# A change to a kernel

A Trainium2 kernel in Tile for eight cores. Each change is traced through the code before it is run; then its result is given, and at the end why.

## The inputs

From the reference program:

~~~python
kernel_name = 'mk_xattn_seq_d1_seqx_r4_04629a'
~~~

The reference program's inputs, by name, type and shape, before any split over the cores:

~~~text
x: bfloat16 [4, 1024, 256]
ctx_1024: bfloat16 [4, 77, 256]
L0_xattn_sa_ln_g: bfloat16 [256]
L0_xattn_sa_ln_b: bfloat16 [256]
L0_xattn_sa_in_w: bfloat16 [768, 256]
L0_xattn_sa_in_b: bfloat16 [768]
L0_xattn_sa_out_w: bfloat16 [256, 256]
L0_xattn_sa_out_b: bfloat16 [256]
L0_xattn_ca_q_ln_g: bfloat16 [256]
L0_xattn_ca_q_ln_b: bfloat16 [256]
L0_xattn_ca_kv_ln_g: bfloat16 [256]
L0_xattn_ca_kv_ln_b: bfloat16 [256]
L0_xattn_ca_in_w: bfloat16 [768, 256]
L0_xattn_ca_in_b: bfloat16 [768]
L0_xattn_ca_out_w: bfloat16 [256, 256]
L0_xattn_ca_out_b: bfloat16 [256]
L0_xattn_moe_ln_g: bfloat16 [256]
L0_xattn_moe_ln_b: bfloat16 [256]
L0_xattn_router_w: bfloat16 [8, 256]
L0_xattn_router_b: bfloat16 [8]
L0_xattn_e_fc1_w: bfloat16 [8, 1024, 256]
L0_xattn_e_fc1_b: bfloat16 [8, 1024]
L0_xattn_e_fc2_w: bfloat16 [8, 256, 1024]
L0_xattn_e_fc2_b: bfloat16 [8, 256]
~~~

## The kernel

This version passes the check below.

~~~python
import concourse.bass as bass
import concourse.tile as tile
from concourse import mybir
from concourse.libnrt import PhysicalAddress, get_dma_mask_from_physical, logical_to_physical_core_id
from concourse.masks import make_identity
BF = mybir.dt.bfloat16
F32 = mybir.dt.float32
U32 = mybir.dt.uint32
I32 = mybir.dt.int32
F16 = mybir.dt.float16
ACT = mybir.ActivationFunctionType
ALU = mybir.AluOpType
AX = mybir.AxisListType
P = 128
D = 256
S = 1024
OWN = 512
H = 16
NE = 8
FF = 1024
KC = 77
BLK = 64
NBLK = 24
NPAIR = NBLK // 2
SLOTS = BLK * NBLK
SAFE = 1e18
PRE = "L0_xattn_"
def input_shard_spec():
    b = ("core_a", "core_b")
    return {"x": (b, None, None), "ctx_1024": (b, None, None)}
def kernel(tc, ins, outs):
    nc = tc.nc
    w = {k[len(PRE):]: v for k, v in ins.items() if k.startswith(PRE)}
    with (
        tc.sbuf_pool(name="const", bufs=1) as cp,
        tc.sbuf_pool(name="work", bufs=2) as wp,
        tc.psum_pool(name="psum", bufs=1) as pp,
    ):
        Kernel(nc, tc, ins, w, outs[0], cp, wp, pp).run()
class SaUnit:
    def __init__(self, k, t, hq, kc):
        self.k, self.t, self.hq, self.kc = k, t, hq, kc
    def scores(self):
        k, kc = self.k, self.kc
        self.sc = k.big()
        for b in range(2):
            k.nc.tensor.matmul(self.sc[:, b, :].rearrange("p (h q) -> p h q", h=4), k.kT[:, self.hq, kc * P:(kc + 1) * P],
                               k.qM[:, self.hq, 4 * b:4 * b + 4, self.t * P:(self.t + 1) * P], start=True, stop=True)
    def exp(self):
        self.ex = self.k.wp.tile([P, 2, 512], BF, name="ex", tag="ex", bufs=4)
        self.k.nc.scalar.activation(self.ex[:], self.sc[:], ACT.Exp, scale=0.25)
    def av(self):
        k, kc, hq = self.k, self.kc, self.hq
        e = self.ex[:].rearrange("p a b -> p (a b)")
        if kc == 0:
            k.sa_acc = k.acc((P, 8, 32))
            k.nc.tensor.matmul(k.sa_acc[:].rearrange("p a b -> p (a b)"), k.zero[:, 0:P], k.zero[:, 0:256], start=True, stop=False)
        for h in range(8):
            k.nc.tensor.matmul(k.sa_acc[:, h, 0:17], e[:, h * P:(h + 1) * P], k.V[:, kc, hq * 8 + h, :], start=False, stop=kc == 7 and h == 7)
        if kc == 7:
            k.normalize(0, self.t, hq, k.sa_acc, k.a_tok)
            if hq == 1:
                k.side.append(k.chain(self.t))
class CaUnit:
    def __init__(self, k, t, hq, q2T):
        self.k, self.t, self.hq, self.q2T, self.done = k, t, hq, q2T, False
    def scores(self):
        k = self.k
        self.sc = k.big()
        f = self.sc[:].rearrange("p a b -> p (a b)")
        for h in range(8):
            k.nc.tensor.matmul(f[:KC, h * P:(h + 1) * P], k.k2M[:, self.hq, h, :], self.q2T[:, self.hq, :], start=True, stop=True)
    def exp(self):
        self.ex = self.k.wp.tile([P, 2, 512], BF, name="ex", tag="ex", bufs=4)
        self.k.nc.scalar.activation(self.ex[:KC], self.sc[:KC], ACT.Exp, scale=0.25)
    def av(self):
        k = self.k
        acc = k.misc((P, 8, 32))
        e = self.ex[:].rearrange("p a b -> p (a b)")
        for h in range(8):
            k.nc.tensor.matmul(acc[:, h, 0:17], e[:KC, h * P:(h + 1) * P], k.V2[:KC, self.hq * 8 + h, :], start=True, stop=True)
        k.normalize(1, self.t, self.hq, acc, k.a2_tok)
        self.done = True
class Kernel:
    def __init__(self, nc, tc, ins, w, out, cp, wp, pp):
        self.nc, self.tc, self.ins, self.w, self.out = nc, tc, ins, w, out
        self.cp, self.wp, self.pp = cp, wp, pp
        self.halves = pp.tile([P, 2, 256], F32, name="halves")
        self.turn = 0
        self.consts = {}
        self.accs = pp.tile([P, 2, 256], F32, name="accs")
        self.acc_turn = 0
    def big(self, shape=(P, 2, 512), dt=F32):
        return self.pp.tile(list(shape), dt, name="big", tag="big", bufs=3)
    def acc(self, shape=(P, 256)):
        self.acc_turn = 1 - self.acc_turn
        a = self.accs[:, self.acc_turn, :]
        if len(shape) == 3:
            a = a.rearrange("p (a b) -> p a b", a=shape[1])
        return a
    def misc(self, shape=(P, 256), dt=F32):
        self.turn = 1 - self.turn
        a = self.halves[:, self.turn, :]
        n = 1
        for d in shape[1:]:
            n *= d
        if dt != F32:
            a = a.bitcast(dt)
        a = a[0:shape[0], 0:n]
        if len(shape) == 3:
            a = a.rearrange("p (a b) -> p a b", a=shape[1])
        return a
    def const(self, shape, dt, name):
        if name not in self.consts:
            self.consts[name] = self.cp.tile(list(shape), dt, name=name)
        return self.consts[name]
    def run(self):
        self.load()
        E = mybir.EngineType
        with self.tc.manual_schedule(engines={E.PE, E.Activation, E.DVE, E.Pool}):
            self.start()
            self.prepare()
            self.attention()
            self.moe()
            safe = self.values()
            with self.tc.If(safe == 0, preferred_fallthrough_block=False):
                self.exact()
            self.gather()
    def load(self):
        nc, w = self.nc, self.w
        const = self.const
        ctx = self.ins["ctx_1024"]
        early = self.early = const([P, 3, 2048], BF, "early")
        self.xs = early[:, 0, :].rearrange("p (t d) -> p t d", t=8)
        self.vecE = const([3, D], BF, "vecE")
        self.vecL = const([7, D], BF, "vecL")
        self.wT = {nm: const([P, 2, 3 * D], BF, f"{nm}_wT") for nm in ("sa", "ca")}
        self.woT = {nm: const([P, 2, D], BF, f"{nm}_woT") for nm in ("sa", "ca")}
        self.bc = {}
        for nm in ("sa", "ca"):
            self.bc[nm, "v"] = const([P, D], BF, f"{nm}_vb")
            self.bc[nm, "o"] = const([P, D], BF, f"{nm}_ob")
        self.rb = const([P, NE], BF, "rb")
        self.rw = const([NE, D], BF, "rw")
        self.b1 = const([P, FF], BF, "b1")
        nc.gpsimd.memset(self.b1[:], 0.0)
        self.own = const([P, 2], F32, "own")
        nc.gpsimd.memset(self.own[:], 30000.0)
        self.b2 = const([NE, D], BF, "b2")
        self.cx = const([P, D], BF, "cx")
        self.w1T = const([P, NE, 2, FF], BF, "w1T")
        self.w2T = const([P, NE, 8, D], BF, "w2T")
        for i, k in enumerate(("sa_ln_g", "sa_ln_b")):
            nc.scalar.dma_start(out=self.vecE[i:i + 1, :], in_=w[k][:].unsqueeze(0))
        nc.scalar.dma_start(out=self.vecE[2:3, :], in_=w["sa_in_b"][0:256].unsqueeze(0))
        nc.scalar.preload_act_table_set("natural_log_exp_and_others")
        dma = nc.sync.dma_start
        self.load_x()
        nc.sync.dma_start_transpose(self.wT["sa"][:], w["sa_in_w"][:, :])
        dma(out=self.bc["sa", "v"][:], in_=w["sa_in_b"][512:768].partition_broadcast(P))
        dma(out=self.cx[:KC, :], in_=ctx[0, :, :])
        for i, k in enumerate(("ca_q_ln_g", "ca_q_ln_b", "ca_kv_ln_g", "ca_kv_ln_b", "moe_ln_g", "moe_ln_b")):
            dma(out=self.vecL[i:i + 1, :], in_=w[k][:].unsqueeze(0))
        dma(out=self.vecL[6:7, :], in_=w["ca_in_b"][0:256].unsqueeze(0))
        nc.sync.dma_start_transpose(self.wT["ca"][:], w["ca_in_w"][:, :])
        dma(out=self.bc["ca", "v"][:], in_=w["ca_in_b"][512:768].partition_broadcast(P))
        dma(out=self.bc["sa", "o"][:], in_=w["sa_out_b"][:].partition_broadcast(P))
        dma(out=self.bc["ca", "o"][:], in_=w["ca_out_b"][:].partition_broadcast(P))
        nc.sync.dma_start_transpose(self.woT["sa"][:], w["sa_out_w"][:, :])
        nc.sync.dma_start_transpose(self.woT["ca"][:], w["ca_out_w"][:, :])
        dma(out=self.rb[:], in_=w["router_b"][:].partition_broadcast(P))
        dma(out=self.rw[:], in_=w["router_w"][:, :])
        dma(out=self.b1[0:NE, :], in_=w["e_fc1_b"][:, :])
        dma(out=self.b2[:], in_=w["e_fc2_b"][:, :])
        for e in range(NE):
            nc.sync.dma_start_transpose(self.w1T[:, e], w["e_fc1_w"][e, :, :])
            nc.sync.dma_start_transpose(self.w2T[:, e], w["e_fc2_w"][e, :, :])
    def load_x(self):
        for hf in range(2):
            self.nc.sync.dma_start(out=self.xs[:, hf * 4:(hf + 1) * 4, :], in_=self.ins["x"][0, hf * 512:(hf + 1) * 512, :].rearrange("(p t) d -> p t d", p=P))
    def start(self):
        nc, const = self.nc, self.const
        pid = nc.partition_id()
        self.half = half = pid % 2
        self.ident = const([P, P], BF, "ident")
        make_identity(nc, self.ident[:])
        self.eps = const([P, 1], F32, "eps")
        nc.gpsimd.memset(self.eps[:], 1e-5)
        self.neghalf = const([P, 1], F32, "neghalf")
        nc.gpsimd.memset(self.neghalf[:], -0.5)
        self.mask = const([P, 8], F32, "mask")
        nc.gpsimd.memset(self.mask[:], 1.0)
        nc.gpsimd.affine_select(out=self.mask[:], in_=self.mask[:], pattern=[[-16, 8]], compare_op=ALU.is_ge, fill=0.0, base=0, channel_multiplier=1)
        nc.gpsimd.affine_select(out=self.mask[:], in_=self.mask[:], pattern=[[16, 8]], compare_op=ALU.is_ge, fill=0.0, base=15, channel_multiplier=-1)
        self.V = const([P, 8, H, 17], BF, "V")
        nc.gpsimd.memset(self.V[:, :, :, 16:17], 1.0)
        self.iota8 = const([P, NE], F32, "iota8")
        nc.gpsimd.iota(self.iota8[:], [[1, NE]], base=0, channel_multiplier=0, allow_small_or_imprecise_dtypes=True)
        self.iotaS = const([P, SLOTS], F16, "iotaS")
        nc.gpsimd.iota(self.iotaS[:], [[1, SLOTS]], base=0, channel_multiplier=0, allow_small_or_imprecise_dtypes=True)
        self.ones = const([P, P], BF, "ones")
        nc.gpsimd.memset(self.ones[:], 1.0)
        self.upper = const([P, P], BF, "upper")
        nc.gpsimd.affine_select(out=self.upper[:], in_=self.ones[:], pattern=[[1, P]], compare_op=ALU.is_ge, fill=0.0, base=-1, channel_multiplier=-1)
        self.prefix = const([NE, 2, NE], BF, "prefix")
        nc.gpsimd.memset(self.prefix[:], float(BLK))
        nc.gpsimd.affine_select(out=self.prefix[:, 0, :], in_=self.prefix[:, 0, :], pattern=[[1, NE]], compare_op=ALU.is_ge, fill=0.0, base=-1, channel_multiplier=-1)
        nc.gpsimd.affine_select(out=self.prefix[:, 1, :], in_=self.prefix[:, 1, :], pattern=[[1, NE]], compare_op=ALU.is_ge, fill=0.0, base=0, channel_multiplier=-1)
        self.iotaB = const([NE, NBLK], F32, "iotaB")
        nc.gpsimd.iota(self.iotaB[:], [[BLK, NBLK]], base=0, channel_multiplier=0, allow_small_or_imprecise_dtypes=True)
        self.iotaP = const([P, NPAIR], F32, "iotaP")
        nc.gpsimd.iota(self.iotaP[:], [[P, NPAIR]], base=0, channel_multiplier=1, allow_small_or_imprecise_dtypes=True)
        self.V2 = const([P, H, 17], BF, "V2")
        nc.gpsimd.memset(self.V2[:, :, 16:17], 1.0)
        self.zero = const([P, 512], BF, "zero")
        nc.vector.memset(self.zero[:], 0.0)
    def prepare(self):
        nc, const, half = self.nc, self.const, self.half
        xh = self.early[:, 1, :].rearrange("p (t d) -> p t d", t=8)
        nst = const([P, 8, 2], F32, "nst")
        mv = const([P, 8, 2], F32, "mv0")
        rs = const([P, 8], F32, "rs0")
        junk = const([P, D], F32, "junk")
        hT = self.hT = self.early[:, 2, :].rearrange("p (c s) -> p c s", c=2)
        lnE = self.lnE = const([P, 2, 3], F32, "lnE")
        self.kT = const([P, 2, S], BF, "kT")
        self.qc = const([P, 2, OWN], BF, "qc")
        self.qM = const([P, 2, 8, OWN], BF, "qM")
        warm = self.big()
        for i in range(10):
            nc.tensor.matmul(warm[:, i % 2, :], self.zero[:, 0:P], self.zero[:], start=True, stop=True)
        def act_stats(t):
            nc.scalar.activation(junk[:], self.xs[:, t, :], ACT.Identity, scale=-1.0 / D, accum_out=nst[:, t, 0:1])
            nc.scalar.activation(junk[:], self.xs[:, t, :], ACT.Square, bias=nst[:, t, 0:1], accum_out=nst[:, t, 1:2])
        def xhat(t):
            if t < 6:
                nc.vector.tensor_scalar(xh[:, t, :], self.xs[:, t, :], mv[:, t, 0:1], rs[:, t:t + 1], ALU.subtract, ALU.mult)
            else:
                nc.vector.tensor_scalar(xh[:, t, :], self.xs[:, t, :], nst[:, t, 0:1], rs[:, t:t + 1], ALU.add, ALU.mult)
        def tr_half(hf):
            ps = self.big((P, 2, 512), BF)
            for t in range(4):
                for dc in range(2):
                    nc.tensor.transpose(ps[:, dc, t * P:(t + 1) * P], xh[:, hf * 4 + t, dc * P:(dc + 1) * P], self.ident[:])
            return ps
        def evac_half(hf, ps):
            dst = hT[:, :, hf * 512:(hf + 1) * 512]
            nc.vector.tensor_scalar(dst[:, 0], ps[:, 0, :], lnE[:, 0, 0:1], lnE[:, 0, 1:2], ALU.mult, ALU.add)
            nc.scalar.activation(dst[:, 1], ps[:, 1, :], ACT.Identity, scale=lnE[:, 1, 0:1], bias=lnE[:, 1, 1:2])
        act_stats(6)
        self.stats_many([self.xs[:, t, :] for t in range(4)], [mv[:, t, :] for t in range(4)])
        self.rstd(rs[:, 0:4], mv[:, 0:4, 1])
        act_stats(7)
        ps = self.misc((P, 2, 4), BF)
        for dc in range(2):
            nc.tensor.transpose(ps[:, dc, 0:3], self.vecE[:, dc * P:(dc + 1) * P], self.ident[:3, :3])
        self.stats_many([self.xs[:, t, :] for t in (4, 5)], [mv[:, t, :] for t in (4, 5)])
        self.rstd(rs[:, 4:6], mv[:, 4:6, 1])
        self.rstd(rs[:, 6:8], nst[:, 6:8, 1], scale=1.0 / D)
        for t in range(4):
            xhat(t)
        nc.vector.tensor_copy(lnE[:], ps[:, :, 0:3])
        p0 = tr_half(0)
        xhat(4)
        xhat(5)
        evac_half(0, p0)
        xhat(6)
        xhat(7)
        p1 = tr_half(1)
        evac_half(1, p1)
        k0 = self.k_mm(0, 0, self.big())
        self.q_proj(0, 0, 256)
        k1 = self.k_mm(0, 1, self.big())
        nc.scalar.activation(self.kT[:, 0, 0:512], k0[:, 0, :], ACT.Copy)
        self.q_mask(0, 0, 256, range(0, 6))
        for h in range(6, 8):
            nc.scalar.activation(self.qM[:, 0, h, 0:256], self.qc[:, 0, 0:256], ACT.Copy, scale=self.mask[:, h:h + 1])
        nc.vector.tensor_copy(self.kT[:, 0, 512:1024], k1[:, 0, :])
        self.xbo = const([P, 4, D], F32, "xbo")
        for t in range(4):
            nc.gpsimd.tensor_tensor(self.xbo[:, t, :], self.xs[:, bass.ds(half * 4 + t, 1), :].rearrange("p a d -> p (a d)"), self.bc["sa", "o"][:], ALU.add)
    def stats_many(self, xs, mvs):
        sts = []
        for xa in xs:
            st = self.wp.tile([P, 6], F32, name="st", tag="st", bufs=8)
            self.nc.vector.bn_stats(st[:], xa)
            sts.append(st)
        for st, mv in zip(sts, mvs):
            self.nc.vector.bn_aggr(mv, st[:])
    def stats(self, xa, mv, p=P):
        st = self.wp.tile([P, 6], F32, name="st", tag="st", bufs=8)
        self.nc.vector.bn_stats(st[:p], xa)
        self.nc.vector.bn_aggr(mv, st[:p])
    def rstd(self, r, var, scale=1.0, p=P):
        self.nc.scalar.activation(r, var, ACT.Ln, bias=self.eps[:p, 0:1], scale=scale)
        self.nc.scalar.activation(r, r, ACT.Exp, scale=-0.5)
    def k_mm(self, g, hf, ps):
        for dc in range(2):
            self.nc.tensor.matmul(ps[:, 0, :], self.wT["sa"][:, dc, D + g * P:D + (g + 1) * P], self.hT[:, dc, hf * 512:(hf + 1) * 512], start=dc == 0, stop=dc == 1)
        return ps
    def k_proj(self, g, c0):
        ps = self.misc()
        for dc in range(2):
            self.nc.tensor.matmul(ps[:], self.wT["sa"][:, dc, D + g * P:D + (g + 1) * P], self.hT[:, dc, c0:c0 + 256], start=dc == 0, stop=dc == 1)
        self.nc.vector.tensor_copy(self.kT[:, g, c0:c0 + 256], ps[:])
    def q_proj(self, g, c0, n):
        nc = self.nc
        ps = self.misc()
        for dc in range(2):
            nc.tensor.matmul(ps[:, :n], self.wT["sa"][:, dc, g * P:(g + 1) * P], self.hT[:, dc, bass.ds(self.half * OWN + c0, n)], start=dc == 0, stop=dc == 1)
        nc.vector.tensor_scalar(self.qc[:, g, c0:c0 + n], ps[:, :n], self.lnE[:, g, 2:3], None, ALU.add)
    def q_mask(self, g, c0, n, heads, eng=None):
        for h in heads:
            (eng or self.nc.vector).tensor_scalar(self.qM[:, g, h, c0:c0 + n], self.qc[:, g, c0:c0 + n], self.mask[:, h:h + 1], None, ALU.mult)
    def v_proj(self, kt):
        nc = self.nc
        ps = self.misc()
        for dc in range(2):
            nc.tensor.matmul(ps[:, :D], self.hT[:, dc, kt * P:(kt + 1) * P], self.wT["sa"][:, dc, 2 * D:3 * D], start=dc == 0, stop=dc == 1)
        nc.vector.tensor_tensor(self.V[:, kt, :, 0:16], ps[:, :D].rearrange("p (h r) -> p h r", r=16),
                                self.bc["sa", "v"][:].rearrange("p (h r) -> p h r", r=16), ALU.add)
    def background(self):
        nc, const = self.nc, self.const
        for kt in range(2, 8):
            yield lambda: self.v_proj(kt)
        for c0 in range(0, S, 256):
            yield lambda: self.k_proj(1, c0)
        yield lambda: self.q_proj(1, 0, 256)
        yield lambda: self.q_mask(1, 0, 256, range(4))
        yield lambda: self.q_mask(1, 0, 256, range(4, 8))
        for g in range(2):
            yield lambda: self.q_proj(g, 256, 256)
            for hh in range(4):
                yield lambda: self.q_mask(g, 256, 256, range(2 * hh, 2 * hh + 2))
        self.lnL = const([P, 2, 7], F32, "lnL")
        def vecs():
            ps = self.misc((P, 2, 8), BF)
            for dc in range(2):
                nc.tensor.transpose(ps[:, dc, 0:7], self.vecL[:, dc * P:(dc + 1) * P], self.ident[:7, :7])
            nc.vector.tensor_copy(self.lnL[:], ps[:, :, 0:7])
        yield vecs
        ch = const([P, D], BF, "ch")
        cT = const([P, 2, KC], BF, "cT")
        cmv = const([P, 2], F32, "cmv")
        crs = const([P, 1], F32, "crs")
        yield lambda: self.stats(self.cx[:KC, :], cmv[:KC, :], KC)
        yield None
        yield None
        def ctx_x():
            self.rstd(crs[:KC], cmv[:KC, 1:2], p=KC)
            nc.vector.tensor_scalar(ch[:KC, :], self.cx[:KC, :], cmv[:KC, 0:1], crs[:KC, 0:1], ALU.subtract, ALU.mult)
        yield ctx_x
        def ctx_t():
            ps = self.misc((P, 2, KC + 3), BF)
            for dc in range(2):
                nc.tensor.transpose(ps[:, dc, :KC], ch[:KC, dc * P:(dc + 1) * P], self.ident[:KC, :KC])
            for dc in range(2):
                nc.vector.tensor_scalar(cT[:, dc, :], ps[:, dc, :KC], self.lnL[:, dc, 2:3], self.lnL[:, dc, 3:4], ALU.mult, ALU.add)
        yield ctx_t
        kc2 = const([P, 2, KC], BF, "kc2")
        self.k2M = const([P, 2, 8, KC], BF, "k2M")
        def ctx_k():
            ps = self.misc((P, 2, 128))
            for g in range(2):
                for dc in range(2):
                    nc.tensor.matmul(ps[:, g, :KC], self.wT["ca"][:, dc, D + g * P:D + (g + 1) * P], cT[:, dc, :], start=dc == 0, stop=dc == 1)
            nc.vector.tensor_copy(kc2[:], ps[:, :, :KC])
        yield ctx_k
        def ctx_v():
            ps = self.misc()
            for dc in range(2):
                nc.tensor.matmul(ps[:KC, :D], cT[:, dc, :], self.wT["ca"][:, dc, 2 * D:3 * D], start=dc == 0, stop=dc == 1)
            nc.vector.tensor_tensor(self.V2[:KC, :, 0:16], ps[:KC, :D].rearrange("p (h r) -> p h r", r=16),
                                    self.bc["ca", "v"][:KC, :].rearrange("p (h r) -> p h r", r=16), ALU.add)
        yield ctx_v
        def k2mask(g):
            for h in range(8):
                nc.gpsimd.tensor_scalar(self.k2M[:, g, h, :], kc2[:, g, :], self.mask[:, h:h + 1], None, ALU.mult)
        yield lambda: k2mask(0)
        yield lambda: k2mask(1)
        self.rwT = const([P, 2, NE], BF, "rwT")
        def small():
            ps = self.misc((P, 128), BF)
            for dc in range(2):
                nc.tensor.transpose(ps[:, dc * NE:(dc + 1) * NE], self.rw[:, dc * P:(dc + 1) * P], self.ident[:NE, :NE])
            nc.vector.tensor_copy(self.rwT[:], ps[:, 0:2 * NE].rearrange("p (c e) -> p c e", c=2))
        yield small
    def attention(self):
        nc, const = self.nc, self.const
        self.x2 = self.xbo
        self.x2o = const([P, 4, D], F32, "x2o")
        self.x3 = self.x2o
        self.h3T = const([P, 2, OWN], BF, "h3T")
        self.a_tok = const([P, 4, H, 16], BF, "a_tok")
        self.a2_tok = const([P, 4, H, 16], BF, "a2_tok")
        self.gate = const([P, 4, NE], BF, "gate")
        self.pick = const([P, 2, 4, NE], F32, "pick")
        self.A = const([P, 4, NE], BF, "A")
        self.rank = const([P, 4, NE], F32, "rank")
        self.xm = const([P, 4, D], BF, "xm")
        self.dr = const([P, 2, 2, 4, H], F32, "dr")
        self.den, self.rcp = self.dr[:, 0], self.dr[:, 1]
        order = ((0, 0), (1, 0), (0, 1), (1, 1), (2, 0), (2, 1), (3, 0), (3, 1))
        self.stream = [SaUnit(self, t, hq, kc) for t, hq in order for kc in range(8)]
        self.stream.reverse()
        self.urgent = []
        self.side = [self.background()]
        self.fifo = []
        for i in range(3):
            self.issue()
            if i < 2:
                self.v_proj(i)
        while self.fifo or self.side:
            if self.fifo:
                u = self.fifo.pop(0)
                u.exp()
                self.issue()
                u.av()
            for g in list(self.side):
                step = next(g, self)
                if step is self:
                    self.side.remove(g)
                elif step is not None:
                    step()
            if not self.fifo:
                self.issue()
    def issue(self):
        if self.urgent:
            u = self.urgent.pop(0)
        elif self.stream:
            u = self.stream.pop()
        else:
            return
        u.scores()
        self.fifo.append(u)
    def normalize(self, which, t, hq, acc, dst):
        nc = self.nc
        den = self.den[:, which, t, hq * 8:hq * 8 + 8]
        rcp = self.rcp[:, which, t, hq * 8:hq * 8 + 8]
        nc.vector.reciprocal(rcp, acc[:, :, 16])
        nc.vector.tensor_tensor(dst[:, t, hq * 8:hq * 8 + 8, :], acc[:, :, 0:16], rcp.unsqueeze(2).broadcast_to([P, 8, 16]), ALU.mult)
        nc.vector.tensor_copy(den, acc[:, :, 16])
    def chain(self, t, exact=False):
        nc, wp = self.nc, self.wp
        st = {}
        q0 = t * P
        def tr(src):
            ps = self.misc((P, 2, P), BF)
            for dc in range(2):
                nc.tensor.transpose(ps[:, dc, :], src[:, dc * P:(dc + 1) * P], self.ident[:])
            st["ps"] = ps
        def tr_a(src):
            tr(src[:, t].rearrange("p h r -> p (h r)"))
            aT = wp.tile([P, 2, P], BF, name="aT", tag="aT", bufs=2)
            nc.vector.tensor_copy(aT[:], st["ps"][:])
            st["aT"] = aT
        def outp(nm, res, dst):
            ps = self.misc((P, D))
            for dc in range(2):
                nc.tensor.matmul(ps[:], st["aT"][:, dc, :], self.woT[nm][:, dc, :], start=dc == 0, stop=dc == 1)
            nc.vector.tensor_tensor(dst[:, t, :], ps[:], res[:, t, :], ALU.add)
            mv = wp.tile([P, 2], F32, name="mv", tag="mv", bufs=2)
            self.stats(dst[:, t, :], mv[:])
            st["mv"] = mv
        def xhat(src):
            r = wp.tile([P, 1], F32, name="rstd", tag="rstd", bufs=2)
            nc.gpsimd.tensor_tensor(r[:], st["mv"][:, 1:2], self.eps[:], ALU.add)
            nc.gpsimd.tensor_tensor(r[:], r[:], self.neghalf[:], ALU.pow)
            xh = self.xm[:, t, :]
            nc.vector.tensor_scalar(xh, src[:, t, :], st["mv"][:, 0:1], r[:], ALU.subtract, ALU.mult)
            st["xh"] = xh
        def tr_h(dst, i):
            tr(st["xh"])
            for dc in range(2):
                nc.vector.tensor_scalar(dst(dc), st["ps"][:, dc, :], self.lnL[:, dc, i:i + 1], self.lnL[:, dc, i + 1:i + 2], ALU.mult, ALU.add)
        yield None
        yield lambda: tr_a(self.a_tok)
        yield lambda: outp("sa", self.xbo, self.x2)
        yield None
        yield None
        yield lambda: xhat(self.x2)
        nc.gpsimd.tensor_tensor(self.x2o[:, t, :], self.x2[:, t, :], self.bc["ca", "o"][:], ALU.add)
        h2T = wp.tile([P, 2, P], BF, name="h2T", tag="h2T", bufs=2)
        yield lambda: tr_h(lambda dc: h2T[:, dc, :], 0)
        q2T = wp.tile([P, 2, P], BF, name="q2T", tag="q2T", bufs=2)
        def q2p():
            ps = self.misc((P, 2, P))
            for g in range(2):
                for dc in range(2):
                    nc.tensor.matmul(ps[:, g, :], self.wT["ca"][:, dc, g * P:(g + 1) * P], h2T[:, dc, :], start=dc == 0, stop=dc == 1)
            for g in range(2):
                nc.vector.tensor_scalar(q2T[:, g, :], ps[:, g, :], self.lnL[:, g, 6:7], None, ALU.add)
        yield q2p
        yield None
        if exact:
            yield lambda: self.exact_ca(t, q2T)
        else:
            us = [CaUnit(self, t, hq, q2T) for hq in range(2)]
            self.urgent += us
            while not us[1].done:
                yield None
            yield None
        yield lambda: tr_a(self.a2_tok)
        yield lambda: outp("ca", self.x2o, self.x3)
        yield None
        yield None
        yield lambda: xhat(self.x3)
        if t == 3 and not exact:
            yield self.check
        yield lambda: tr_h(lambda dc: self.h3T[:, dc, q0:q0 + P], 4)
        lg = wp.tile([P, NE], F32, name="lg", tag="lg", bufs=2)
        mx = wp.tile([P, 8], F32, name="mx", tag="mx", bufs=2)
        ix = wp.tile([P, 8], U32, name="ix", tag="ix", bufs=2)
        ixf = wp.tile([P, 2], F32, name="ixf", tag="ixf", bufs=2)
        d = wp.tile([P, 4], F32, name="dd", tag="dd", bufs=2)
        g1 = wp.tile([P, NE], F32, name="g1", tag="g1", bufs=2)
        def logits():
            ps = self.misc()
            for dc in range(2):
                nc.tensor.matmul(ps[:, :NE], self.h3T[:, dc, t * P:(t + 1) * P], self.rwT[:, dc, :], start=dc == 0, stop=dc == 1)
            nc.vector.tensor_tensor(lg[:], ps[:, :NE], self.rb[:], ALU.add)
            nc.vector.max_with_indices(mx[:], ix[:], lg[:])
            nc.vector.tensor_copy(ixf[:], ix[:, 0:2])
            nc.vector.tensor_tensor(d[:, 0:1], mx[:, 1:2], mx[:, 0:1], ALU.subtract)
            for k in range(2):
                nc.vector.tensor_scalar(self.pick[:, k, t, :], self.iota8[:], ixf[:, k:k + 1], None, ALU.is_equal)
            nc.vector.tensor_tensor(self.A[:, t, :], self.pick[:, 0, t, :], self.pick[:, 1, t, :], ALU.add)
        yield logits
        yield None
        yield None
        def gates():
            nc.scalar.activation(d[:, 1:2], d[:, 0:1], ACT.Exp)
            ps = self.misc((P, NE))
            nc.tensor.matmul(ps[:], self.upper[:], self.A[:, t, :], start=True, stop=t == 0)
            for k in range(t):
                nc.tensor.matmul(ps[:], self.ones[:], self.A[:, k, :], start=False, stop=k == t - 1)
            nc.vector.tensor_copy(self.rank[:, t, :], ps[:])
            nc.vector.tensor_scalar(d[:, 2:3], d[:, 1:2], 1.0, None, ALU.add)
            nc.vector.reciprocal(d[:, 2:3], d[:, 2:3])
            nc.vector.tensor_tensor(d[:, 3:4], d[:, 1:2], d[:, 2:3], ALU.mult)
            nc.vector.tensor_scalar(g1[:], self.pick[:, 0, t, :], d[:, 2:3], None, ALU.mult)
            nc.vector.scalar_tensor_tensor(self.gate[:, t, :], self.pick[:, 1, t, :], d[:, 3:4], g1[:], ALU.mult, ALU.add)
        yield gates
    def check(self):
        nc, const = self.nc, self.const
        tot = const([P, 1], F32, "tot")
        totb = const([P, 1], BF, "totb")
        self.safe = const([1, 1], I32, "safe")
        nc.vector.tensor_reduce(tot[:], self.dr[:].rearrange("p a b c d -> p (a b c d)"), axis=AX.X, op=ALU.add)
        nc.vector.tensor_copy(totb[:], tot[:])
        ps = self.misc((1, 1))
        nc.tensor.matmul(ps, totb[:], self.ones[:, 0:1], start=True, stop=True)
        nc.vector.tensor_scalar(self.safe[:], ps, SAFE, None, ALU.is_le)
    def values(self):
        E = mybir.EngineType
        return self.nc.values_load(self.safe[0:1, 0:1], engines=(E.PE, E.Activation, E.DVE, E.Pool, E.SP), min_val=0, max_val=1,
                                   skip_runtime_bounds_check_because="the result of a comparison")
    def exact(self):
        nc = self.nc
        nc.scalar.preload_act_table_set("natural_log_exp_and_others")
        self.load_x()
        self.prepare()
        for kt in range(2):
            self.v_proj(kt)
        for step in self.background():
            if step is not None:
                step()
        for t in range(4):
            for hq in range(2):
                acc = self.acc((P, 8, 32))
                for h in range(8):
                    ps = self.big()
                    for b in range(2):
                        nc.tensor.matmul(ps[:, b, :], self.qM[:, hq, h, t * P:(t + 1) * P], self.kT[:, hq, b * 512:(b + 1) * 512], start=True, stop=True)
                    ex = self.row_exp(ps[:].rearrange("p a b -> p (a b)"), S)
                    exT = self.columns(ex, 8, P)
                    for kc in range(8):
                        nc.tensor.matmul(acc[:, h, 0:17], exT[:, kc, :], self.V[:, kc, hq * 8 + h, :], start=kc == 0, stop=kc == 7)
                self.normalize(0, t, hq, acc, self.a_tok)
            for step in self.chain(t, exact=True):
                if step is not None:
                    step()
        self.moe()
    def exact_ca(self, t, q2T):
        nc = self.nc
        for hq in range(2):
            acc = self.acc((P, 8, 32))
            for h in range(8):
                ps = self.big((P, KC))
                nc.tensor.matmul(ps[:], q2T[:, hq, :], self.k2M[:, hq, h, :], start=True, stop=True)
                exT = self.columns(self.row_exp(ps[:], KC), 1, KC)
                nc.tensor.matmul(acc[:, h, 0:17], exT[:KC, 0, :], self.V2[:KC, hq * 8 + h, :], start=True, stop=True)
            self.normalize(1, t, hq, acc, self.a2_tok)
    def row_exp(self, sc, n):
        nc, wp = self.nc, self.wp
        m = wp.tile([P, 2], F32, name="rowmax", tag="rowmax", bufs=2)
        nc.vector.tensor_reduce(m[:, 0:1], sc, axis=AX.X, op=ALU.max)
        nc.vector.tensor_scalar(m[:, 1:2], m[:, 0:1], -0.25, None, ALU.mult)
        ex = wp.tile([P, S], BF, name="ex", tag="ex", bufs=4)
        nc.scalar.activation(ex[:, 0:n], sc, ACT.Exp, scale=0.25, bias=m[:, 1:2])
        return ex
    def columns(self, ex, k, n):
        nc = self.nc
        ps = self.big((P, 8, P), BF)
        for i in range(k):
            nc.tensor.transpose(ps[:n, i, :], ex[:, i * n:(i + 1) * n], self.ident[:])
        exT = self.wp.tile([P, 8, P], BF, name="ex", tag="ex", bufs=4)
        nc.vector.tensor_copy(exT[:n, 0:k, :], ps[:n, 0:k, :])
        return exT
    def moe(self):
        nc, const, wp = self.nc, self.const, self.wp
        nc.scalar.preload_act_table_set("gelu_and_others")
        hot = const([P, NBLK], BF, "hot")
        lo = const([P, NBLK], F32, "hotlo")
        cnt = self.misc((NE, 1))
        for t in range(4):
            nc.tensor.matmul(cnt, self.A[:, t, :], self.ones[:, 0:1], start=t == 0, stop=t == 3)
        cn = const([NE, 1], F32, "cn")
        nc.vector.tensor_copy(cn[:], cnt)
        more = const([NE, NBLK], F32, "more")
        nc.vector.tensor_scalar(more[:], self.iotaB[:], cn[:], None, ALU.is_lt)
        nb = const([NE, 1], F32, "nb")
        nc.vector.tensor_reduce(nb[:], more[:], axis=AX.X, op=ALU.add)
        nbb = const([NE, 1], BF, "nbb")
        nc.vector.tensor_copy(nbb[:], nb[:])
        pre = const([NE, 2, NE], BF, "pre")
        nc.vector.tensor_scalar(pre[:], self.prefix[:], nb[:], None, ALU.mult)
        ps = self.misc((P, 2, NE))
        nc.tensor.matmul(ps.rearrange("p a b -> p (a b)"), self.ones[0:NE, :], pre[:].rearrange("p a b -> p (a b)"), start=True, stop=True)
        ps2 = self.misc((NE, 2))
        for i in range(2):
            nc.tensor.matmul(ps2[:, i:i + 1], self.prefix[:, i, :], nbb[:], start=True, stop=True)
        lim = const([P, 2, NE], F32, "lim")
        nc.vector.tensor_copy(lim[:], ps)
        nc.vector.tensor_tensor(self.rank[:], self.rank[:], lim[:, 0:1, :].broadcast_to([P, 4, NE]), ALU.add)
        sel = const([P, 2, 4, NE], F32, "sel")
        nc.vector.tensor_tensor(sel[:], self.pick[:], self.rank[:].unsqueeze(1).broadcast_to([P, 2, 4, NE]), ALU.mult)
        slot = const([P, 2, 4], F32, "slot")
        nc.vector.tensor_reduce(slot[:], sel[:], axis=AX.X, op=ALU.add)
        disp = self.qM[:].rearrange("p a b c -> p (a b c)")[:, 0:4 * SLOTS].rearrange("p (t s) -> p t s", t=4)
        comb = self.early[:].rearrange("p a b -> p (a b)").rearrange("p (n t k) -> p n t k", n=NPAIR, t=4)
        xd = const([P, 2, SLOTS], BF, "xd")
        spare = self.qM[:].rearrange("p a b c -> p (a b c)")[:, 4 * SLOTS:]
        def onehot(g, t):
            cs = slice(g * 512, (g + 1) * 512)
            nc.vector.tensor_scalar(disp[:, t, cs], self.iotaS[:, cs], slot[:, 0, t:t + 1], None, ALU.is_equal)
            nc.vector.scalar_tensor_tensor(disp[:, t, cs], self.iotaS[:, cs], slot[:, 1, t:t + 1], disp[:, t, cs], ALU.is_equal, ALU.add)
            nc.sync.dma_start_transpose(comb[:, 4 * g:4 * g + 4, t, :], disp[:, t, cs])
        def dispatch(g):
            cs = slice(g * 512, (g + 1) * 512)
            ps = self.big()
            for dc in range(2):
                for t in range(4):
                    nc.tensor.matmul(ps[:, dc, :], self.xm[:, t, dc * P:(dc + 1) * P], disp[:, t, cs], start=t == 0, stop=t == 3)
            nc.vector.tensor_scalar(xd[:, 0, cs], ps[:, 0, :], self.lnL[:, 0, 4:5], self.lnL[:, 0, 5:6], ALU.mult, ALU.add)
            nc.scalar.activation(xd[:, 1, cs], ps[:, 1, :], ACT.Identity, scale=self.lnL[:, 1, 4:5], bias=self.lnL[:, 1, 5:6])
        y = self.big((P, 2, 2, 256))
        gT = spare[0:NE, SLOTS:SLOTS + OWN]
        w1s, w2s, h1 = {}, {}, {}
        def stage(b):
            w1s[b] = wp.tile([P, 2, FF], BF, name="w1s", tag="w1s", bufs=3)
            w2s[b] = wp.tile([P, 8, D], BF, name="w2s", tag="w2s", bufs=5)
            src = self.w1T[:, bass.ds(ex[b], 1), :, :].rearrange("p a c f -> p (a c) f")
            if b < 2:
                nc.sync.dma_start(out=w1s[b][:], in_=src)
            else:
                nc.vector.tensor_copy(w1s[b][:], src)
            src = self.w2T[:, bass.ds(ex[b], 1), :, :].rearrange("p a c f -> p (a c) f")
            if b % 2:
                nc.sync.dma_start(out=w2s[b][:], in_=src)
            elif b % 4 or b == 0:
                nc.scalar.activation(w2s[b][:], src, ACT.Copy)
            else:
                nc.vector.tensor_copy(w2s[b][:], src)
        for i in range(14):
            nc.tensor.matmul(y[:, i % 2].rearrange("p a b -> p (a b)"), self.zero[:, 0:P], self.zero[:], start=True, stop=i < 12)
        onehot(0, 0)
        past = const([1, NBLK, NE], F32, "past")
        nc.vector.tensor_tensor(past[:], self.iotaB[0:1, :].unsqueeze(2).broadcast_to([1, NBLK, NE]), lim[0:1, 1:2, :].broadcast_to([1, NBLK, NE]), ALU.is_ge)
        be = const([1, NBLK], F32, "be")
        nc.vector.tensor_reduce(be[:], past[:], axis=AX.X, op=ALU.add)
        bei = const([1, NBLK], I32, "bei")
        nc.vector.tensor_scalar(bei[:], be[:], float(NE - 1), None, ALU.min)
        E = mybir.EngineType
        _, ex = nc.values_load_multi_w_load_instructions(bei[0:1, :], engines=(E.DVE, E.Activation, E.SP), min_val=0, max_val=NE - 1,
            skip_runtime_bounds_check_because="a count of comparisons, clamped to NE - 1 above")
        stage(0)
        stage(1)
        for t in range(1, 4):
            onehot(0, t)
        nc.vector.tensor_copy(self.own[0:NE, :], ps2)
        blk0 = self.iotaS[:].rearrange("p (b s) -> p b s", s=BLK)[:, :, 0]
        nc.vector.tensor_scalar(lo[:], blk0, self.own[:, 0:1], None, ALU.is_ge)
        nc.vector.scalar_tensor_tensor(hot[:], blk0, self.own[:, 1:2], lo[:], ALU.is_lt, ALU.mult)
        def fc1(j):
            pb = self.big((P, 8, 2, BLK))
            b = 2 * j
            two = hot[:, b:b + 2].unsqueeze(2).broadcast_to([P, 2, BLK])
            for c in range(8):
                nc.tensor.matmul(pb[:, c], self.b1[:, c * P:(c + 1) * P], two, start=True, stop=False)
                for k in range(2):
                    for dc in range(2):
                        nc.tensor.matmul(pb[:, c, k, :], w1s[b + k][:, dc, c * P:(c + 1) * P], xd[:, dc, (b + k) * BLK:(b + k + 1) * BLK], start=False, stop=k == 1 and dc == 1)
            h1[j] = wp.tile([P, 8, 2, BLK], BF, name="h1", tag="h1", bufs=3)
            nc.scalar.activation(h1[j][:], pb[:], ACT.Gelu)
        def gates(g):
            for b in range(4 * g, 4 * g + 4):
                for t in range(4):
                    nc.tensor.matmul(gps[:, b, :], disp[:, t, b * P:(b + 1) * P], self.gate[:, t, :], start=t == 0, stop=t == 3)
            cs = slice(4 * g, 4 * g + 4)
            nc.vector.tensor_tensor(under[:, cs, :], gps[:, cs, :], mine[:, cs, :], ALU.mult)
            nc.vector.tensor_reduce(gsl[:, cs], under[:, cs, :], axis=AX.X, op=ALU.add)
        def fc2(j):
            ps = self.acc((P, D))
            for c in range(8):
                for k in range(2):
                    nc.tensor.matmul(ps[64 * k:64 * k + 64, :], h1[j][:, c, k, :], w2s[2 * j + k][:, c, :], start=c == 0, stop=c == 7, tile_position=(0, 64 * k))
            eo = wp.tile([P, D], BF, name="eo", tag="eo", bufs=4)
            nc.vector.tensor_scalar(eo[:], ps[:], gsl[:, j:j + 1], None, ALU.mult)
            return eo
        def combine(j, eo):
            for t in range(4):
                nc.tensor.matmul(y[:, t // 2, t % 2, :], comb[:, j, t, :], eo[:], start=False, stop=j == NPAIR - 1 and t % 2 == 1)
        dispatch(0)
        gps = self.misc((P, NPAIR, NE))
        mine = const([P, NPAIR, NE], F32, "mine")
        under = const([P, NPAIR, NE], F32, "under")
        ip = self.iotaP[:].unsqueeze(2).broadcast_to([P, NPAIR, NE])
        nc.vector.tensor_tensor(mine[:], ip, lim[:, 0:1, :].broadcast_to([P, NPAIR, NE]), ALU.is_ge)
        nc.vector.tensor_tensor(under[:], ip, lim[:, 1:2, :].broadcast_to([P, NPAIR, NE]), ALU.is_lt)
        nc.vector.tensor_tensor(mine[:], mine[:], under[:], ALU.mult)
        gsl = const([P, NPAIR], F32, "gsl")
        eos = {}
        for j in range(NPAIR):
            fc1(j)
            if j == 0:
                ps3 = self.misc((NE, OWN), BF)
                for t in range(4):
                    nc.tensor.transpose(ps3[:, t * P:(t + 1) * P], self.gate[:, t, :], self.ident[:])
                nc.vector.tensor_copy(gT, ps3)
                for t in range(4):
                    nc.tensor.matmul(y[:, t // 2, t % 2, :], gT[:, t * P:(t + 1) * P], self.b2[:], start=False, stop=False)
                gates(0)
            if j + 1 < NPAIR:
                stage(2 * j + 2)
                stage(2 * j + 3)
            g, r = j // 4, j % 4
            if g < 2:
                for t in ((0, 1), (2,), (3,), ())[r]:
                    onehot(g + 1, t)
                if r == 3:
                    dispatch(g + 1)
                    gates(g + 1)
            if j > 0:
                eos[j - 1] = fc2(j - 1)
            if j > 1:
                combine(j - 2, eos[j - 2])
        eos[NPAIR - 1] = fc2(NPAIR - 1)
        combine(NPAIR - 2, eos[NPAIR - 2])
        combine(NPAIR - 1, eos[NPAIR - 1])
        self.yb = const([P, 4, D], BF, "yb")
        for t in range(4):
            nc.vector.tensor_tensor(self.yb[:, t, :], y[:, t // 2, t % 2, :], self.x3[:, t, :], ALU.add)
    def gather(self):
        nc, tc = self.nc, self.tc
        every = self.w1T[:].rearrange("p e c f -> p e (c f)")[:, :, 0:1024]
        rows = self.out.rearrange("b s d -> (b s) d").rearrange("(r p t) d -> p r (t d)", p=P, t=4)
        nc.sync.dma_start(out=rows[:, 0], in_=self.yb[:].rearrange("p t d -> p (t d)"))
        with tc.collective(replica_groups=[list(range(8))], shared_outs=[every], sems=2) as cc:
            for arm in tc.SwitchCoreId([mybir.EngineType.Pool]):
                rank = arm.logical % 8
                base = arm.logical - rank
                def phys(r):
                    return logical_to_physical_core_id(base + r, arm.node_id_4)
                if rank:
                    root = PhysicalAddress.from_phys(phys(0), node_id=arm.node_id_4)
                    for c in range(2):
                        cc.remote_dma(every[:, rank, c * 512:(c + 1) * 512], self.yb[:, 2 * c:2 * c + 2, :].rearrange("p t d -> p (t d)"),
                                      remote_sem=cc.sems[c], pid=root.pnc, routing_id=root.rid,
                                      dma_engine_mask=get_dma_mask_from_physical(phys(rank), phys(0)))
                else:
                    cc.wait_entry_barrier(synchronizes=[])
                    engines = sum(get_dma_mask_from_physical(phys(r), phys(0)).bit_count() for r in range(1, 8))
                    for c in range(2):
                        cc.wait_inc(cc.sems[c], engines, acquire=[every[:, :, c * 512:(c + 1) * 512]])
        for c in range(2):
            for r in (1, 3, 5, 7):
                n = min(2, 8 - r)
                nc.sync.dma_start(out=rows[:, r:r + n, c * 512:(c + 1) * 512], in_=every[:, r:r + n, c * 512:(c + 1) * 512])
~~~

## The check

Each version is built for the chip and then run in the instruction-level simulator with its race detector on. The run must end, and the outputs must be finite and agree with the reference within bounds. A version can fail by a data race, a semaphore race, a deadlock, NaN or inf, wrong values, a read of memory that it has not written, or a refusal by the build. The simulator fills memory that was never written with NaN and refuses most reads of bytes that still belong to an earlier tile. Tile gives a tile its slot at its first write; tiles of one tag take their slots in the order in which the code first writes them, while other ready work may be reordered; a deadlock over slots is found when the kernel is built. The race detector takes semaphore waits and drains, with what follows from them, as order. Queue order serves between TensorE's matmuls and transposes, except in the row-tile case below; on another engine it does not order a compute instruction's write after an earlier compute instruction's read, whatever the distance. It also counts as data races, when nothing orders them, two engines on one PSUM bank and 32-partition quadrant, reads included; two matmuls from different row tiles of one tiling mode into one bank and quadrant; and two Pool instructions in which different Q7 cores both read or both write the same 16 partitions, the cores being counted from each operand's start partition. A wait on an engine's compute instruction covers its earlier compute instructions. Most reads of SBUF or PSUM bytes last written under another tensor's name are refused, padding included.

## Change 1, to the kernel above

~~~diff
--- before.py
+++ after.py
@@ -121,7 +121,7 @@
             self.start()
             self.prepare()
             self.attention()
-            self.moe()
+            self.moe(check=True)
             safe = self.values()
             with self.tc.If(safe == 0, preferred_fallthrough_block=False):
                 self.exact()
@@ -373,11 +373,12 @@
             nc.vector.tensor_tensor(self.V2[:KC, :, 0:16], ps[:KC, :D].rearrange("p (h r) -> p h r", r=16),
                                     self.bc["ca", "v"][:KC, :].rearrange("p (h r) -> p h r", r=16), ALU.add)
         yield ctx_v
-        def k2mask(g):
-            for h in range(8):
-                nc.gpsimd.tensor_scalar(self.k2M[:, g, h, :], kc2[:, g, :], self.mask[:, h:h + 1], None, ALU.mult)
-        yield lambda: k2mask(0)
-        yield lambda: k2mask(1)
+        def k2mask(g, heads):
+            for h in heads:
+                nc.vector.tensor_scalar(self.k2M[:, g, h, :], kc2[:, g, :], self.mask[:, h:h + 1], None, ALU.mult)
+        for g in range(2):
+            for hh in range(0, 8, 4):
+                yield lambda: k2mask(g, range(hh, hh + 4))
         self.rwT = const([P, 2, NE], BF, "rwT")
         def small():
             ps = self.misc((P, 128), BF)
@@ -398,8 +399,7 @@
         self.A = const([P, 4, NE], BF, "A")
         self.rank = const([P, 4, NE], F32, "rank")
         self.xm = const([P, 4, D], BF, "xm")
-        self.dr = const([P, 2, 2, 4, H], F32, "dr")
-        self.den, self.rcp = self.dr[:, 0], self.dr[:, 1]
+        self.rcp = const([P, 2, 4, H], F32, "rcp")
         order = ((0, 0), (1, 0), (0, 1), (1, 1), (2, 0), (2, 1), (3, 0), (3, 1))
         self.stream = [SaUnit(self, t, hq, kc) for t, hq in order for kc in range(8)]
         self.stream.reverse()
@@ -435,11 +435,9 @@
         self.fifo.append(u)
     def normalize(self, which, t, hq, acc, dst):
         nc = self.nc
-        den = self.den[:, which, t, hq * 8:hq * 8 + 8]
         rcp = self.rcp[:, which, t, hq * 8:hq * 8 + 8]
         nc.vector.reciprocal(rcp, acc[:, :, 16])
         nc.vector.tensor_tensor(dst[:, t, hq * 8:hq * 8 + 8, :], acc[:, :, 0:16], rcp.unsqueeze(2).broadcast_to([P, 8, 16]), ALU.mult)
-        nc.vector.tensor_copy(den, acc[:, :, 16])
     def chain(self, t, exact=False):
         nc, wp = self.nc, self.wp
         st = {}
@@ -505,8 +503,6 @@
         yield None
         yield None
         yield lambda: xhat(self.x3)
-        if t == 3 and not exact:
-            yield self.check
         yield lambda: tr_h(lambda dc: self.h3T[:, dc, q0:q0 + P], 4)
         lg = wp.tile([P, NE], F32, name="lg", tag="lg", bufs=2)
         mx = wp.tile([P, 8], F32, name="mx", tag="mx", bufs=2)
@@ -543,14 +539,17 @@
         yield gates
     def check(self):
         nc, const = self.nc, self.const
-        tot = const([P, 1], F32, "tot")
-        totb = const([P, 1], BF, "totb")
+        tot = const([P, 3], F32, "tot")
+        ok = const([P, 1], BF, "ok")
         self.safe = const([1, 1], I32, "safe")
-        nc.vector.tensor_reduce(tot[:], self.dr[:].rearrange("p a b c d -> p (a b c d)"), axis=AX.X, op=ALU.add)
-        nc.vector.tensor_copy(totb[:], tot[:])
+        r = self.rcp[:].rearrange("p b c d -> p (b c d)")
+        nc.vector.tensor_reduce(tot[:, 0:1], r, axis=AX.X, op=ALU.add)
+        nc.vector.tensor_reduce(tot[:, 1:2], r, axis=AX.X, op=ALU.min)
+        nc.vector.tensor_scalar(tot[:, 2:3], tot[:, 0:1], SAFE, None, ALU.is_le)
+        nc.vector.scalar_tensor_tensor(ok[:], tot[:, 1:2], 1e-18, tot[:, 2:3], ALU.is_ge, ALU.mult)
         ps = self.misc((1, 1))
-        nc.tensor.matmul(ps, totb[:], self.ones[:, 0:1], start=True, stop=True)
-        nc.vector.tensor_scalar(self.safe[:], ps, SAFE, None, ALU.is_le)
+        nc.tensor.matmul(ps, ok[:], self.ones[:, 0:1], start=True, stop=True)
+        nc.vector.tensor_scalar(self.safe[:], ps, P - 0.5, None, ALU.is_ge)
     def values(self):
         E = mybir.EngineType
         return self.nc.values_load(self.safe[0:1, 0:1], engines=(E.PE, E.Activation, E.DVE, E.Pool, E.SP), min_val=0, max_val=1,
@@ -607,7 +606,7 @@
         exT = self.wp.tile([P, 8, P], BF, name="ex", tag="ex", bufs=4)
         nc.vector.tensor_copy(exT[:n, 0:k, :], ps[:n, 0:k, :])
         return exT
-    def moe(self):
+    def moe(self, check=False):
         nc, const, wp = self.nc, self.const, self.wp
         nc.scalar.preload_act_table_set("gelu_and_others")
         hot = const([P, NBLK], BF, "hot")
@@ -731,6 +730,8 @@
         nc.vector.tensor_tensor(mine[:], mine[:], under[:], ALU.mult)
         gsl = const([P, NPAIR], F32, "gsl")
         eos = {}
+        if check:
+            self.check()
         for j in range(NPAIR):
             fc1(j)
             if j == 0:
~~~

### Trace

1. The hunks, in order.
- `run`: `self.moe(check=True)`; the call in `exact` keeps `check=False`.
- `background`: `k2mask` moves from GpSimd to VectorE, in four lambdas of four heads; touches `k2M`, `kc2`, `mask`; two more yields.
- `attention`: `dr`/`den` removed; new const `rcp` [P,2,4,16] F32.
- `normalize`: the `den` copy out of `acc` is dropped.
- `chain`: `yield self.check` removed; one `misc` call and one yield fewer at t == 3.
- `check`: `tot` [P,3], `ok` [P,1] BF; sum and min over `rcp`; matmul into `misc((1,1))`; `safe` = count >= 127.5.
- `moe`: `self.check()` is called after `gps = self.misc(...)`, before the j loop; one more `misc` call there.

2. `k2mask` closures. Do the lambdas see stale `g`, `hh`? In `attention`, `step = next(g, self)` is followed at once by `step()`, and `exact` runs `step()` inside `for step in self.background()`. The generator is suspended at the yield, so the values are (0,0), (0,4), (1,0), (1,4), and all 16 slices are written. Operands are bf16 SBUF with an F32 pointer scalar, all from partition 0: one quadrant, legal for VectorE. `kc2` comes from an earlier VectorE copy; Tile tracks that read by tile history.

3. Is `k2M` written before `CaUnit.scores` is traced? Background yields: 6 + 4 + 3 + 10 = 23; `vecs` 24, stats 25, None 26 and 27, `ctx_x` 28, `ctx_t` 29, `ctx_k` 30, `ctx_v` 31, `k2mask` 32 to 35, `small` 36. One runs per trip. Unit (0,1) is third in `order`, so its kc == 7 `av` falls on trip 24, where `chain(0)` joins and yields first. Its yields: None 24, `tr_a` 25, `outp` 26, None 27 and 28, `xhat` 29, `tr_h` 30, `q2p` 31, None 32. `self.urgent += us` runs on trip 33; `issue` on trip 34 traces `scores` for hq 0, and trip 35 for hq 1.
- hq 0 needs `k2M[:, 0]`, traced on trips 32 and 33: before 34.
- hq 1 needs `k2M[:, 1]`: heads 0-3 are traced on trip 34, heads 4-7 on trip 35. Within a trip `self.issue()` comes before the `for g in list(self.side)` loop. So on trip 35 `k.k2M[:, self.hq, h, :]` is read for h = 4..7 before `k2mask(1, range(4, 8))` is traced.

4. Recount, since this decides a fault. Three units are issued before the loop; each trip pops one. Trip n handles unit n; units 17-24 are (0,1), with unit 24 at kc 7. `k.side.append(k.chain(self.t))` happens in `u.av()`, before `list(self.side)` is taken, so the chain steps on trip 24. Background comes first in `side`, and its n-th yield is on trip n. Counting background again: `v_proj` 1-6; `k_proj` 7-10; `q_proj`, two `q_mask` 11-13; g = 0: 14-18; g = 1: 19-23; `vecs` 24. Cross-check with the passing code: `k2mask(0)` on 32, `k2mask(1)` on 33, both before the issues on 34 and 35; `lnL` on 24 precedes `tr_h` on 30; `small` on 34. Consistent. Chain again: yields 1 None, 2 `tr_a`, 3 `outp`, 4 None, 5 None, 6 `xhat`, 7 `tr_h`, 8 `q2p`, 9 None land on trips 24 to 32; the tenth `next` on 33 fills `urgent`. `if not self.fifo: self.issue()` does not fire, the fifo holding three. `urgent.pop(0)` gives hq 0 on 34 and hq 1 on 35. The count of step 3 stands.

5. Consequence. On trip 35 TensorE's `matmul(f[:KC, h * P:(h + 1) * P], k.k2M[:, 1, h, :], ...)` for h = 4..7 is traced ahead of its writer. Tile draws dependencies from the traced access history, so the later VectorE write to `k2M[:, 1, 4:8, :]` waits behind the read instead of feeding it. No other line writes those bytes earlier: `k2M` is a const tile whose only writer is `k2mask`. The tile has its slot from trip 32, and heads 4-7 of g = 1 (4 × 77 × 2 = 616 bytes per partition) are unwritten when read. This holds on every schedule and every core, for t = 0. The simulator either flags the read or supplies NaN, which goes through `Exp` into `acc`, `rcp[:, 1, 0, 12:16]` and `a2_tok`. A NaN in `rcp` would give `safe` = 0 and send the run through `exact`, but only after NaN has passed through the router and `moe`.

6. `rwT`: `small` slips to trip 36. `logits` for t = 0 comes only after `us[1].done` (issued on 35, `av` on trip 38) and seven more steps. Written in time. `small` uses a `misc` half and evacuates it in the same step, so the shifted turn does no harm there.

7. `misc` turns in `moe`. Call the `cnt` half A. Then `ps` B, `ps2` A, `gps` B. In the passing code `ps3` takes A. With `check` inserted: check's `ps` takes A (`ps2` was already copied into `own`), and `ps3 = self.misc((NE, OWN), BF)` takes B, the half of `gps`. Is `gps` live then? At j == 0 the order is transposes into `ps3`, `tensor_copy(gT, ps3)`, the `b2` matmuls, then `gates(0)`. `gps` is first written in `gates(0)` with `start=t == 0`, after the copy; both are views of `halves`, so Tile orders the write after the read. `gps[:, b, :]` for b = 0..3 is overwritten on all 128 partitions; the Trainium skill, PSUM — Partial Sum Buffer, states that a first matmul clears the bank's bits and overwrites, so the bf16 leftovers do not add in. Groups b run one after another. No `misc` call follows in the loop (`fc2` uses `acc`). This suspicion closes.

8. `check` reads all of `rcp`. `normalize(0, ...)` and `normalize(1, ...)` cover both `which`, t 0..3, hq 0..1: 128 values, all traced before `moe`, since `attention` loops until `side` is empty. `tot[:, 2:3]` is written before `ok` reads it. The matmul sums 128 ones exactly in fp32; `P - 0.5` passes at 128. `safe` is written before `values()`.

9. The dropped `den` copy was a last VectorE reader of `acc`; the `tensor_tensor` read remains and Tile orders the next matmul into that half after it. SBUF shrinks by 512 bytes from `dr`.

10. Weighing. The hunks in `check`, `moe` and `normalize` close. The one fault is certain: CaUnit (t 0, hq 1) reads `k2M[:, 1, 4:8, :]` on trip 35 before `k2mask` writes it. It is ordered by Tile, so no race is expected. The forecast is a read of unwritten memory, with NaN on the way as the second way it may surface.

Verdict before the run: it reads memory that it has not written, or goes out of bounds (chance of passing: 10 in 100).

### Result

The version read memory that it had not written, or went out of bounds.

~~~text
concourse.bass_interp.WorkerFailure: Worker process crashed during simulation: 1 (exit code 1), 2 (exit code 1), 3 (exit code 1), 4 (exit code 1), 5 (exit code 1), 6 (exit code 1), 7 (exit code 1), 8 (exit code 1)
Worker 1 raised RuntimeError: Attempt to read data for sbuf tensor k2M_838 (id: 105) accessed memory that's uninitialized
(The other workers' errors are in this exception's `raised`, and on stderr.)
~~~

## Trying a fix

Step 5 found this fault: `k2M_838` in the message is the `k2M` tile, whose slices `k2M[:, 1, 4:8, :]` are read by `CaUnit.scores` on trip 35 before `k2mask(1, range(4, 8))` writes them. The masks must finish by trip 34; `ctx_v`, first needed on trip 37, can follow them.

~~~diff
--- before.py
+++ after.py
@@ -373,5 +373,4 @@
             nc.vector.tensor_tensor(self.V2[:KC, :, 0:16], ps[:KC, :D].rearrange("p (h r) -> p h r", r=16),
                                     self.bc["ca", "v"][:KC, :].rearrange("p (h r) -> p h r", r=16), ALU.add)
-        yield ctx_v
         def k2mask(g, heads):
             for h in heads:
@@ -380,4 +379,5 @@
             for hh in range(0, 8, 4):
                 yield lambda: k2mask(g, range(hh, hh + 4))
+        yield ctx_v
         self.rwT = const([P, 2, NE], BF, "rwT")
         def small():
~~~

`ctx_k` stays on trip 30, so the four masks fall on trips 31 to 34, ahead of the reads on 34 and 35. `ctx_v` lands on 35, two trips before hq 0's `av` reads `V2` on 37; `small` stays on 36. The number of yields and `misc` calls is unchanged, and each `misc` half is still evacuated within its step. What remains is a second fault in the moved `check`, which steps 7 and 8 make unlikely. Chance of passing: 90 in 100.

The patched version passed the check.

The run confirms that finishing the masks by trip 34 removes the refused read, and that `check` inside `moe` passes with it; the patched version was not run on a chip. It cures the fault by program order alone and keeps the four VectorE steps of four heads. It gives up only the early place of `ctx_v`. Another mend in `background` would be to merge each half into one step of eight heads and leave `ctx_v` on trip 31: the masks then fall on trips 32 and 33, as in the original kernel.

## Why change 1 failed

The deciding rule comes from the code: `attention` takes one step from each side generator per trip, and `self.issue()` comes before `for g in list(self.side)`. A slice read by scores that this `issue` traces on one trip has to be written before the loop or by a side step of an earlier trip. Only the closing `if not self.fifo: self.issue()` comes after the side steps of its own trip, and it does not fire here.

In the original kernel two `k2mask` steps, on trips 32 and 33, wrote all heads before the scores of trips 34 and 35.

By the code, a chip would be harmed too (not run): stale SBUF bytes serve as keys for four heads of t = 0. The output is wrong unless those bytes happen to hold the right keys or to make `check` send the run through `exact`.

The trace in hindsight. Step 3 decided it, and step 4's recount holds.

The result settles step 5's open doubt: the simulator refused the read rather than passing NaN on, so the path from there through `rcp` and `exact` was not run. Steps 2, 5, 7 and 9 assumed that Tile tracks dependencies inside `manual_schedule`, whose code is not printed. The patched version keeps `check` inside `moe` and goes without the `den` copy, so its pass agrees with steps 7 to 9, though no run tested those hunks alone. The trace named no second fault.

To carry over. When a change adds or moves yields in a generator that is stepped once per trip beside other generators, recount the trip on which each later write is traced. Compare it with the trip of its first reader, including the order of the two within one trip.
